# A change to a kernel

A Trainium2 kernel in raw Bass. Each change is traced through the code before it is run; then its result is given, and at the end why.

## The inputs

From the reference program:

~~~python
kernel_name = 'mk_xattn_ffn_d1_seqx_r4_475a6a'
~~~

The reference program's inputs, by name, type and shape:

~~~text
x: float32 [2, 512, 512]
ctx_2048: float32 [2, 1024, 512]
L0_xattn_q_w: float32 [512, 512]
L0_xattn_q_b: float32 [512]
L0_xattn_k_w: float32 [512, 512]
L0_xattn_k_b: float32 [512]
L0_xattn_v_w: float32 [512, 512]
L0_xattn_v_b: float32 [512]
L0_xattn_k_img_w: float32 [512, 512]
L0_xattn_k_img_b: float32 [512]
L0_xattn_v_img_w: float32 [512, 512]
L0_xattn_v_img_b: float32 [512]
L0_xattn_o_w: float32 [512, 512]
L0_xattn_o_b: float32 [512]
L0_xattn_norm_q_w: float32 [512]
L0_xattn_norm_k_w: float32 [512]
L0_xattn_norm_k_img_w: float32 [512]
L0_ffn_in_gamma: float32 [512]
L0_ffn_in_beta: float32 [512]
L0_ffn_agg_w: float32 [512, 512]
L0_ffn_agg_b: float32 [512]
L0_ffn_pn_gamma: float32 [512]
L0_ffn_pn_beta: float32 [512]
L0_ffn_d1_w: float32 [512, 2048]
L0_ffn_d1_b: float32 [2048]
L0_ffn_d2_w: float32 [2048, 512]
L0_ffn_d2_b: float32 [512]
L0_ffn_bc_w: float32 [512, 512]
L0_ffn_bc_b: float32 [512]
L0_ffn_gate_w: float32 [512, 512]
L0_ffn_gate_b: float32 [512]
L0_ffn_out_gamma: float32 [512]
L0_ffn_out_beta: float32 [512]
~~~

## The kernel

This version passes the check below. Parts that the changes do not touch are left out, as marked.

~~~python
from contextlib import ExitStack
import numpy as np
import concourse.bass as bass
from concourse import mybir
F32 = mybir.dt.float32
F32R = mybir.dt.float32r
ALU = mybir.AluOpType
ACT = mybir.ActivationFunctionType
AX = mybir.AxisListType
P = 128
D = 512
KC = D // P
NB = 2
TOK = 512
KEYS = 1024
IMG = 257
IMG_CHUNK = IMG // P
NH = 16
HD = D // NH
HPG = P // HD
NG = NH // HPG
QH = TOK // 2
NU = 2 * NB * NG
CH = KEYS // P
PAIRS = 6
NP = 2
XS = 6
F_EVERY = 3
LEAD = 4
HID = 2048
K_STEPS = 4
CHUNKS = 1
EPS_LN = 1e-5
EPS = 1e-6
SCALE = 1.0 / float(np.sqrt(np.float32(HD)))
COLS = ['L0_xattn_q_b', 'L0_xattn_k_b', 'L0_xattn_k_img_b', 'L0_xattn_norm_q_w', 'L0_xattn_norm_k_w',
        'L0_xattn_norm_k_img_w', 'L0_xattn_v_b', 'L0_xattn_v_img_b', 'L0_ffn_in_gamma', 'L0_ffn_in_beta',
        'L0_ffn_pn_gamma', 'L0_ffn_pn_beta']
QB, KB, KIB, NQ, NK, NKI, VB, VIB, ING, INB, PNG, PNB = range(len(COLS))
ROWS = ['L0_xattn_o_b', 'L0_ffn_gate_b', 'L0_ffn_out_gamma', 'L0_ffn_out_beta']
R_O, R_GATE, R_OG, R_OB = range(4)
def make_plan():
    plan = []
    add = lambda *e: plan.append(e)
    def proj(tile):
        kind = TILES[tile]
        for oc in range(KC):
            for piece in range(2 if kind[0] == 'k' and kind[2] == 0 else 1):
                add('proj', tile, oc, piece)
    def v(b, chunks):
        for c in chunks:
            add('v', b, c)
            if c == IMG_CHUNK:
                add('vimg', b)
            add('vstore', b, c)
# ... lines 56 to 102 left out
    ahead = 8 + LEAD
    extra = {}
    def at(step, *e):
        extra.setdefault(step, []).append(e)
    def closed(s):
        while any((s + n + ahead) % 8 == 1 for n in range(1, KC // CHUNKS)):
            s += 1
        return s
# ... lines 111 to 120 left out
    for k in range(K_STEPS):
# ... lines 122 to 124 left out
        for kc in range(KC):
            at(s + kc // CHUNKS, 'ch_d1', k, kc)
        s += KC // CHUNKS
        at(s, 'ch_gelu', k)
        at(s + 1, 'ch_hT', k)
        s = closed(s + 2)
        for m in range(KC):
            at(s + m // CHUNKS, 'ch_d2', k, m)
        s += KC // CHUNKS
        at(s, 'ch_sum', k)
        if k < K_STEPS - 1:
            at(s, 'ch_stat', 3 + k)
        s += 1
    at(s, 'ch_turn', 1 + K_STEPS)
    at(s + 1, 'ch_bc')
    at(s + 2, 'ch_spread', 0)
    at(s + 2, 'ch_spread', 1)
    s += 3
    at(s, 'res2')
    for f in range(8):
        if f >= 6:
            s = max(s, 8 * NU)
        while (s + 4 + ahead) % 8 == 1 and s + 4 < 8 * NU:
            s += 1
        at(s, 'f_stat', f)
        at(s + 1, 'f_norm', f)
        at(s + 2, 'f_turn', f)
        at(s + 3, 'f_gate', f, 0)
        at(s + 4, 'f_gate', f, 1)
        at(s + 5, 'f_exp', f)
        at(s + 6, 'f_sig', f)
        at(s + 8, 'f_stat2', f)
        at(s + 9, 'f_out', f)
        s += F_EVERY
    cut = {s for s, es in extra.items() for e in es if e[0] in ('ch_d1', 'ch_d2', 'f_gate') and e[2] > 0
           and not any(x[:2] == e[:2] and x[2] == 0 for x in es)}
    for k in range(4):
        s = 8 * NG * (k + 1) + (1 if k < 3 else 0)
        for n in range(2):
            while s in cut:
                s += 1
            extra.setdefault(s, []).insert(n if k == 3 else 0, ('o', k, n))
            s += 1 if k < 3 else 0
    for t in range(ahead):
        add('S1', t)
    last = max(max(extra), 8 * NU)
    for r in range(last + 1):
        if r < 8 * NU:
            add('S2', r)
            if r % 8 == 0 and r > 0 and r // 8 + 2 < NU:
                add('load', r // 8 + 2)
            if r % 8 == 1 and r // 8 + 1 < NU and r > 8:
                add('load_v', r // 8 + 1)
        if 1 <= r <= 8 * NU:
            add('PV', r - 1)
            if r % 8 == 0:
                add('attn', r // 8 - 1)
        t = r + ahead
        if t % 8 == 1 and t // 8 <= NU:
            add('shift', t // 8 - 1)
        if r < 12:
            add('late', r)
        for e in extra.get(r, []):
            plan.append(e)
        if t < 8 * NU:
            add('S1', t)
        if t % 8 == 0 and t <= 8 * NU:
            add('logs', t // 8 - 1)
    first = [i for i, e in enumerate(plan) if e == ('S1', 8)][0]
    plan.insert(first + 1, ('logs', 0))
    first = [i for i, e in enumerate(plan) if e == ('S1', 9)][0]
    plan.insert(first + 1, ('shift', 0))
    return plan
TILES = [('q', 1), ('q', 0), ('k', 0, 0), ('k', 0, 1), ('k', 1, 0), ('k', 1, 1)]
SPLITS = ['wq', 'wki', 'wk', 'c00', 'c01', 'wvi', 'wv', 'c10', 'c11']
JOBS = {'xT': 'dve', 'proj': 'act', 'sumsq': 'act', 'v': 'act', 'vimg': 'act', 'shift': 'dve', 'o': 'dve',
        'ch_turn': 'dve', 'ch_agg': 'dve', 'ch_d1': 'dve', 'ch_hT': 'dve', 'ch_d2': 'dve', 'ch_sum': 'dve',
        'ch_bc': 'dve', 'ch_spread': 'dve', 'f_turn': 'act', 'f_gate': 'dve'}
PV_BANK = 6
SHARED_BANK = 7
def build(nc, T, out):
    plan = make_plan()
    jobs = [e for e in plan if e[0] in JOBS and not (e[0] in ('ch_d1', 'ch_d2') and e[2] < KC - 1)
            and not (e[0] == 'f_gate' and e[2] == 0)]
    for n, e in enumerate(plan):
        if e[0] in ('ch_d1', 'ch_d2', 'f_gate') and e[2] == 0:
            end = plan.index((e[0], e[1], 1 if e[0] == 'f_gate' else KC - 1))
            within = [x for x in plan[n:end] if x[0] in JOBS and x[:2] != e[:2]]
            assert not within, within
    job_at = {e: n for n, e in enumerate(jobs)}
    n_first = next(n for n, e in enumerate(jobs) if e[0] == 'shift')
    bank_of = [n % 8 if n < n_first else SHARED_BANK for n in range(len(jobs))]
    def emptied(n):
        eng = JOBS[jobs[n][0]]
        return eng, sum(JOBS[e[0]] == eng for e in jobs[:n + 1])
    def before_in_bank(bank, n):
        return max((m for m in range(n) if bank_of[m] == bank), default=None)
    def pieces(tile):
        kind = TILES[tile]
        if kind[0] == 'q':
            return [('wq', 0, 512, 0, 512, QB, None)]
        if kind[2] == 1:
            return [('wk', 0, 512, 0, 512, KB, NK)]
        return [('wki', 0, IMG + 1, 0, IMG, KIB, NKI), ('wk', IMG - 1, 512, IMG, 512, KB, NK)]
    def unit(u):
        k = u // NG
        return 1 - k // NB, k % NB, u % NG
    def pair_slot(u, j):
        n = 2 * u + j // 2
        return n % PAIRS, j % 2, n // PAIRS
    ctx = ExitStack()
    with ctx:
        base = (nc.sbuf_base + 63) // 64 * 64
        KB_ = 1024
        def sb(name, shape, dt, off):
            return nc.alloc_sbuf_tensor_at(name, shape, dt, offset=base + int(off))
        kst = sb("kst", [P, PAIRS, 2, KEYS], F32R, 0)
        qst = sb("qst", [P, PAIRS, 2, QH], F32R, 48 * KB_)
        o = 60 * KB_
        colp = sb("colp", [P, len(COLS), KC], F32, o); o += 256
        rows = sb("rows", [P, 4, D], F32, o); o += 8 * KB_
        chrow = sb("chrow", [P, D], F32, o); o += 2 * KB_
        d1b = sb("d1b", [P, D], F32, o)
# ... lines 248 to 301 left out
        xTt = sb("xTt", [P, 2, KC, P], F32, arena + 8 * KB_)
        zt = sb("zt", [P, 3, D], F32, arena + 12 * KB_)
        attT = sb("attT", [P, NG, QH], F32, rest + 17 * KB_)
        bcb1 = sb("bcb1", [P, D], F32, rest + 21 * KB_)
        x2s = sb("x2s", [P, XS, D], F32, rest + 23 * KB_)
        def residual(f):
            return x2s[:, f, :] if f < XS else x2e[:, f - XS, :]
        psum = ctx.enter_context(nc.psum_tensor("psum", [P, 8, 512], F32))
        score1 = psum[:, 0:4, :].rearrange("p (a b) n -> p a (b n)", a=2)
        score2 = psum[:, 4:6, :].rearrange("p b n -> p (b n)")
        kscr = nc.dram_tensor("kscr", (2, NB, D, KEYS), F32).ap()
        qscr = nc.dram_tensor("qscr", (2, 2, D, NB * QH), F32).ap()
        vscr = nc.dram_tensor("vscr", (NB, CH, P, D), F32).ap()
        def sem(name):
            return ctx.enter_context(nc.semaphore(name))
# ... lines 317 to 326 left out
        job_done = sem("job_done")
        emptied_by = {'act': sem("emptied_by_act"), 'dve': sem("emptied_by_dve")}
# ... lines 329 to 336 left out
        max_done = sem("max_done")
        exp1_done = sem("exp1_done")
        ln_done = sem("ln_done")
        negc_done = sem("negc_done")
# ... lines 341 to 343 left out
        pv_done = sem("pv_done")
        attn_done = sem("attn_done")
        act_order = sem("act_order")
        dve_order = sem("dve_order")
        pool_order = sem("pool_order")
        qw_ready = sem("qw_ready")
        ones_ready = sem("ones_ready")
        res_loaded = sem("res_loaded")
        res_ready = sem("res_ready")
        late_loaded = {n: sem("loaded_" + n) for n in ('wo', 'wg', 'agg', 'd1', 'd2', 'bc')}
        chx_zero = sem("chx_zero")
        row_loaded = sem("row_loaded")
        ch_stats = sem("ch_stats")
        ch_rstd = sem("ch_rstd")
        ch_norm = sem("ch_norm")
        gelu_in = sem("gelu_in")
        gelu_done = sem("gelu_done")
        tb_ready = sem("tb_ready")
        f_stats = sem("f_stats")
        f_rstd = sem("f_rstd")
        x2n_done = sem("x2n_done")
        z_ready = sem("z_ready")
        z_exp = sem("z_exp")
        z_clamped = sem("z_clamped")
        gate_done = sem("gate_done")
        mix_done = sem("mix_done")
        x2b_ready = sem("x2b_ready")
        out_ready = sem("out_ready")
        out_stored = sem("out_stored")
        pieces_before = [sum(len(pieces(t)) for t in range(n)) * KC for n in range(7)]
        f_stat_count = {e: n + 1 for n, e in enumerate(e for e in plan if e[0] in ('f_stat', 'f_stat2'))}
        def stores_of(tiles):
            return 16 * (4 * tiles // 2)
        n_const = 4 + 3 + 4 + 2
        i_split = {n: i for i, n in enumerate(SPLITS)}
        tok_of = {('k', 0, 0): 'c00', ('k', 0, 1): 'c01', ('k', 1, 0): 'c10', ('k', 1, 1): 'c11'}
        def last_job(test):
            return max(n for n, e in enumerate(jobs) if test(e))
        split_after = {
            'c00': last_job(lambda e: e[0] == 'proj' and e[1] == 0),
            'c01': last_job(lambda e: e[0] == 'proj' and e[1] == 1),
            'wvi': last_job(lambda e: e[0] == 'proj' and e[1] == 1),
            'c10': last_job(lambda e: e[0] in ('v', 'vimg') and e[1] == 0 and (e[0] == 'vimg' or e[2] < 4)),
            'c11': last_job(lambda e: e[0] == 'v' and e[1] == 0),
        }
        last_k = last_job(lambda e: e[0] == 'proj')
        last_v = last_job(lambda e: e[0] == 'v')
        block = ctx.enter_context(nc.Block())
        @block.sync
        def _(sp):
            x_t = T['x'].rearrange("b (q p) d -> p b q d", p=P)
            def load_raw(i):
                name = SPLITS[i]
                if name[0] == 'w':
                    src = T[name].rearrange("(k p) n -> p k n", p=P)
                else:
                    c0 = int(name[1]) * KEYS + int(name[2]) * 512
                    src = T['ctxT'].rearrange("(k p) n -> p k n", p=P)[:, :, c0:c0 + 512]
                sp.dma_start(raw[:, i % 2], src).then_inc(raw_loaded[i % 2], 16)
# ... lines 403 to 409 left out
            def split(i):
                if i + 2 < len(SPLITS):
                    sp.wait_ge(lo_done, i + 1)
                    load_raw(i + 2)
            def norm(tile):
                kind = TILES[tile]
                for oc in range(KC):
                    n = KC * tile + oc
                    if kind[0] == 'q':
                        dst = qscr[:, kind[1], oc * P:(oc + 1) * P, :]
                    else:
                        dst = kscr[:, kind[1], oc * P:(oc + 1) * P, 512 * kind[2]:512 * kind[2] + 512]
                    sp.wait_ge(norm_done, n + 1)
                    sp.dma_start(dst.rearrange("s p n -> p s n"), hl[:, n % 2].bitcast(F32)).then_inc(hl_stored[n % 2], 16)
            def vstore(b, c):
                i = CH * b + c
                n = job_at[('vimg', b)] if c == IMG_CHUNK else job_at[('v', b, c)]
                sp.wait_ge(emptied_by['act'], emptied(n)[1])
                sp.dma_start(vscr[b, c], vbuf[:, i % 2, :]).then_inc(v_stored[i % 2], 16)
            def load(u):
                h, b, g = unit(u)
                if u == 0:
# ... lines 432 to 435 left out
                    sp.wait_ge(job_done, job_at[('xT', 0, 3)] + 1)
                    sp.wait_ge(lo_done, len(SPLITS))
                if u == 2:
                    for s in range(2):
# ... lines 440 to 455 left out
            def load_v(u):
                h, b, g = unit(u)
                if u == 0:
                    for s in range(2):
                        sp.wait_ge(v_stored[s], 16 * CH)
                    sp.wait_ge(job_done, last_k + 1)
                if u >= 2:
                    sp.wait_ge(pv_done, 8 * (u - 1))
                sp.dma_start(vring[:, u % 2], vscr[b, :, :, P * g:P * (g + 1)].rearrange("c p n -> p c n")).then_inc(v_loaded[u % 2], 16)
            def shift(u):
                sp.wait_ge(emptied_by['dve'], emptied(job_at[('shift', u)])[1])
                slot = pair_slot(u, 0)[0]
                for part in range(2):
                    row = 96 + 2 * part
                    sp.dma_start(qst[row:row + 2, slot:slot + 2].rearrange("s a b n -> s (a b) n").bitcast(F32),
                                 crow[:, part, :].bitcast(F32)).then_inc(shift_loaded[u % 2], 16)
            def ch_row():
                sp.wait_ge(emptied_by['dve'], emptied(job_at[('o', 1, 1)])[1])
                sp.wait_ge(chx_zero, 1)
                for b in range(NB):
                    sp.dma_start(chx[b:b + 1, :], x2s[P - 1:P, 2 * b + 1, :]).then_inc(row_loaded, 16)
            def f_out(f):
                h, b, _ = unit(NG * (f // 2))
                sp.wait_ge(out_ready, f + 1)
                sp.dma_start(out.rearrange("b (q p) d -> b q p d", p=P)[b, 2 * h + f % 2], residual(f))\
                  .then_inc(out_stored, 16)
            steps = {'split': split, 'norm': norm, 'vstore': vstore, 'load': load, 'load_v': load_v, 'shift': shift,
                     'ch_row': ch_row, 'f_out': f_out}
            for e in plan:
                if e[0] in steps:
                    steps[e[0]](*e[1:])
            sp.wait_ge(out_stored, 16 * 8)
        @block.tensor
        def _(pe):
            def open_bank(n):
                m = before_in_bank(bank_of[n], n)
                if m is not None:
                    eng, count = emptied(m)
                    pe.wait_ge(emptied_by[eng], count)
                return psum[:, bank_of[n], :]
            def xT(h, n):
                job = job_at[('xT', h, n)]
                ps = open_bank(job)
                if job == 0:
                    pe.wait_ge(const_loaded, 16 * n_const)
                pe.wait_ge(xn_done, 4 * (1 - h) + n + 1)
                for kc in range(KC):
                    mm = pe.transpose(ps[:, kc * P:(kc + 1) * P], xin[:, 4 * h + n, kc * P:(kc + 1) * P], ident[:, :])
                mm.then_inc(job_done, 1)
            def three_passes(ps, left, right):
                for kc in range(KC):
                    for a, b in ((0, 0), (0, 1), (1, 0)):
                        mm = pe.matmul(ps, left(a, kc), right(b, kc), start=(kc == 0 and a + b == 0), stop=(kc == KC - 1 and a == 1))
                return mm
            def proj(tile, oc, piece):
                kind = TILES[tile]
                w, c0, c1 = pieces(tile)[piece][:3]
                job = job_at[('proj', tile, oc, piece)]
                ps = open_bank(job)
                if oc == 0 and piece == 0:
                    if kind[0] == 'q':
                        pe.wait_ge(emptied_by['dve'], emptied(job_at[('xT', kind[1], 3)])[1])
                        pe.wait_ge(lo_done, i_split['wq'] + 1)
                    else:
                        pe.wait_ge(lo_done, max(i_split[tok_of[kind]], i_split['wk']) + 1)
                x = token_parts[1 - kind[1] if kind[0] == 'q' else kind[2]]
                wt = w_parts[w]
                three_passes(ps[:, 0:c1 - c0], lambda a, kc: wt[:, a, kc, oc * P:(oc + 1) * P],
                             lambda a, kc: x[:, a, kc, c0:c1]).then_inc(job_done, 1)
            def sumsq(tile):
                ps = open_bank(job_at[('sumsq', tile)])
                if tile == 0:
                    pe.wait_ge(ones_ready, 1)
                pe.wait_ge(sumsq_added, tile + 1)
                pe.matmul(ps, inv_d[:, :].to_broadcast([P, P]), ssum[:, :], start=True, stop=True).then_inc(job_done, 1)
            def v_job(job, b, c, w):
                ps = open_bank(job)
                pe.wait_ge(lo_done, i_split[w] + 1)
                pe.wait_ge(lo_done, i_split[f"c{b}{c // 4}"] + 1)
                x = token_parts[c // 4]
                wt = w_parts[w]
                t0 = (c % 4) * P
                three_passes(ps, lambda a, kc: x[:, a, kc, t0:t0 + P], lambda a, kc: wt[:, a, kc, :]).then_inc(job_done, 1)
            def v(b, c):
                v_job(job_at[('v', b, c)], b, c, 'wvi' if c < IMG_CHUNK else 'wv')
            def vimg(b):
                v_job(job_at[('vimg', b)], b, IMG_CHUNK, 'wvi')
            def bank_before_attention(bank):
                eng, count = emptied(before_in_bank(bank, n_first))
                pe.wait_ge(emptied_by[eng], count)
            def S1(t):
                u, s = t // 8, t % 8
                j, qt = s // 2, s % 2
# ... lines 549 to 554 left out
                else:
                    pe.wait_ge(exp1_done, t - 1)
                for half in range(2):
                    mm = pe.matmul(score1[:, t % 2, half * 512:(half + 1) * 512], qst[0:96, slot, jj, qt * P:(qt + 1) * P],
# ... lines 559 to 575 left out
            def PV(r):
# ... lines 577 to 584 left out
                for j in range(HPG):
                    mm = pe.matmul(psum[32 * j:32 * j + 32, PV_BANK, 0:QH], vring[:, u % 2, c, 32 * j:32 * j + 32],
                                   prob[:, r % NP, j * QH:(j + 1) * QH], start=(c == 0), stop=(c == 7))
                mm.then_inc(pv_done, 1)
            def shift(u):
                ps = open_bank(job_at[('shift', u)])
                pe.wait_ge(negc_done, u + 1)
                for qt in range(2):
                    mm = pe.transpose(ps[0:8, qt * P:(qt + 1) * P], negc[:, u % 2, qt * 8:qt * 8 + 8], ident[:, :])
                mm.then_inc(job_done, 1)
            def o(k, n):
                ps = open_bank(job_at[('o', k, n)])
                pe.wait_ge(attn_done, NG * (k + 1))
                if k == 0:
                    pe.wait_ge(late_loaded['wo'], 16)
                for g in range(NG):
                    mm = pe.matmul(ps, attT[:, g, n * P:(n + 1) * P], wo[:, g, :], start=(g == 0), stop=(g == NG - 1))
                mm.then_inc(job_done, 1)
            def ch_turn(i):
                ps = open_bank(job_at[('ch_turn', i)])
                src = chx
                if i == 1 + K_STEPS:
                    pe.wait_ge(emptied_by['dve'], emptied(job_at[('ch_sum', K_STEPS - 1)])[1])
                    src = th
                else:
                    pe.wait_ge(ch_norm, i + 2)
                for kc in range(KC):
                    mm = pe.transpose(ps[:, kc * 32:(kc + 1) * 32], src[:, kc * P:(kc + 1) * P], ident[0:32, 0:32])
                mm.then_inc(job_done, 1)
            def thin(ps, w):
                for kc in range(KC):
                    mm = pe.matmul(ps[0:32, :], tT[:, kc, :], w[:, kc, :], start=(kc == 0), stop=(kc == KC - 1))
                mm.then_inc(job_done, 1)
            def ch_agg():
                ps = open_bank(job_at[('ch_agg',)])
                pe.wait_ge(late_loaded['agg'], 16)
                thin(ps, aggbc)
            def ch_d1(k, kc):
                ps = psum[:, SHARED_BANK, :]
                if kc == 0:
                    open_bank(job_at[('ch_d1', k, KC - 1)])
                    if k == 0:
                        pe.wait_ge(late_loaded['d1'], 64)
                for j in range(4):
                    mm = pe.matmul(ps[32 * j:32 * j + 32, :], tT[:, kc, :], d1[:, kc, 512 * j:512 * (j + 1)],
                                   start=(kc == 0), stop=(kc == KC - 1))
                if kc == KC - 1:
                    mm.then_inc(job_done, 1)
            def ch_hT(k):
                ps = open_bank(job_at[('ch_hT', k)])
                pe.wait_ge(gelu_done, k + 1)
                for m in range(4):
                    mm = pe.transpose(ps[:, m * P:(m + 1) * P], hb[:, m * P:(m + 1) * P], ident[:, :])
                mm.then_inc(job_done, 1)
            def ch_d2(k, j):
                ps = psum[:, SHARED_BANK, :]
                if j == 0:
                    open_bank(job_at[('ch_d2', k, KC - 1)])
                    if k == 0:
                        pe.wait_ge(late_loaded['d2'], 64)
                for m in range(4):
                    mm = pe.matmul(ps[32 * m:32 * m + 32, :], hT[:, m, 32 * j:32 * j + 32], d2[:, 4 * j + m, :],
                                   start=(j == 0), stop=(j == 3))
                if j == KC - 1:
                    mm.then_inc(job_done, 1)
            def ch_sum(k):
                ps = open_bank(job_at[('ch_sum', k)])
                pe.matmul(ps[0:32, :], sel[:, :], hb[:, :], start=True, stop=True).then_inc(job_done, 1)
            def ch_bc():
                ps = open_bank(job_at[('ch_bc',)])
                pe.wait_ge(late_loaded['bc'], 16)
                thin(ps, aggbc)
            def ch_spread(b):
                ps = open_bank(job_at[('ch_spread', b)])
                pe.wait_ge(emptied_by['dve'], emptied(job_at[('ch_bc',)])[1])
                pe.matmul(ps, ident[0:32, b:b + 1].to_broadcast([32, P]), chx[:, :], start=True, stop=True).then_inc(job_done, 1)
            def f_turn(f):
                ps = open_bank(job_at[('f_turn', f)])
                pe.wait_ge(x2n_done, f + 1)
                for kc in range(KC):
                    mm = pe.transpose(ps[:, kc * P:(kc + 1) * P], x2n[:, f % 2, kc * P:(kc + 1) * P], ident[:, :])
                mm.then_inc(job_done, 1)
            def f_gate(f, half):
                ps = psum[:, SHARED_BANK, :]
                if half == 0:
                    open_bank(job_at[('f_gate', f, 1)])
                    if f == 0:
                        pe.wait_ge(late_loaded['wg'], 16)
                for kc in (2 * half, 2 * half + 1):
                    mm = pe.matmul(ps, xTt[:, f % 2, kc, :], wg[:, kc, :], start=(kc == 0), stop=(kc == KC - 1))
                if half == 1:
                    mm.then_inc(job_done, 1)
            steps = {'xT': xT, 'proj': proj, 'sumsq': sumsq, 'v': v, 'vimg': vimg, 'S1': S1, 'S2': S2, 'PV': PV,
                     'shift': shift, 'o': o, 'ch_turn': ch_turn, 'ch_agg': ch_agg, 'ch_d1': ch_d1, 'ch_hT': ch_hT,
                     'ch_d2': ch_d2, 'ch_sum': ch_sum, 'ch_bc': ch_bc, 'ch_spread': ch_spread, 'f_turn': f_turn,
                     'f_gate': f_gate}
            for e in plan:
                if e[0] in steps:
                    steps[e[0]](*e[1:])
        @block.scalar
        def _(act):
            for dst, src in ((colp[:], T['cols']), (ident[:, :], T['ident']), (sel[:, :], T['sel'])):
                act.dma_start(dst, src).then_inc(const_loaded, 16)
            act.dma_start(ind_in[:, :], T['ind']).then_inc(const_loaded, 16)
            for i, n in enumerate(('d2_b', 'agg_b', 'bc_b')):
                act.dma_start(chrow[32 * i:32 * i + 32, :], T[n].partition_broadcast(32)).then_inc(const_loaded, 16)
            for j in range(4):
                act.dma_start(d1b[32 * j:32 * j + 32, :], T['d1_b'][512 * j:512 * (j + 1)].partition_broadcast(32)).then_inc(const_loaded, 16)
            act.dma_start(rows[:, 0:2, :], T['rows'][0:2].partition_broadcast(P)).then_inc(const_loaded, 16)
            act.dma_start(rows[:, 2:4, :], T['rows'][2:4].partition_broadcast(P)).then_inc(const_loaded, 16)
            links = [0]
            def link(ins):
                links[0] += 1
                ins.then_inc(act_order, 1)
                act.wait_ge(act_order, links[0])
            def rstd(dst, var, eps):
                link(act.activation(dst, var, ACT.Ln, bias=eps))
                return act.activation(dst, dst, ACT.Exp, scale=-0.5)
            def split(i):
                name = SPLITS[i]
                act.wait_ge(raw_loaded[i % 2], 16 * (i // 2 + 1))
                if name in split_after:
                    act.wait_ge(job_done, split_after[name] + 1)
                dst = w_parts[name] if name[0] == 'w' else token_parts[int(name[2])]
                act.activation(dst[:, 0], raw[:, i % 2], ACT.Copy).then_inc(hi_done, 1)
            def xstat(h):
                act.wait_ge(x_mean, 2 - h)
                rstd(rs[:, 4 * h:4 * h + 4], mv[:, 4 * h:4 * h + 4, 1], epsln[:, 0:1]).then_inc(x_rstd, 1)
            def proj(tile, oc, piece):
                _, c0, _, k0, k1, bias, _ = pieces(tile)[piece]
                job = job_at[('proj', tile, oc, piece)]
                if oc == 0 and piece == 0:
                    if tile >= 1:
                        act.wait_ge(sumsq_added, tile)
                    if tile == 0:
                        act.wait_ge(ind_ready, 1)
                if tile >= 2 and piece == 0:
                    act.wait_ge(norm_done, KC * (tile - 2) + oc + 1)
                act.wait_ge(job_done, job + 1)
                src = psum[:, bank_of[job], k0 - c0:k1 - c0]
                b = colp[:, bias, oc:oc + 1]
                act.activation(raw4[:, tile % 2, oc, k0:k1], src, ACT.Identity, bias=b)
                act.activation(sq4[:, oc, k0:k1], src, ACT.Square, bias=b).then_inc(emptied_by['act'], 1)
            def sumsq(tile):
                job = job_at[('sumsq', tile)]
                if tile >= 2:
                    act.wait_ge(norm_done, KC * (tile - 1))
                act.wait_ge(job_done, job + 1)
                r = rt[:, tile % 2, :]
                n = emptied(job)[1]
                act.activation(r, psum[:, bank_of[job], :], ACT.Ln, bias=epsf[:, 0:1]).then_inc(emptied_by['act'], 1)
                act.wait_ge(emptied_by['act'], n)
                act.activation(r, r, ACT.Exp, scale=-0.5).then_inc(rms_done, 1)
            def v(b, c):
                i = CH * b + c
                job = job_at[('v', b, c)]
                if i >= 2:
                    act.wait_ge(v_stored[i % 2], 16 * (i // 2))
                act.wait_ge(job_done, job + 1)
                act.copy(vbuf[:, i % 2, :], psum[:, bank_of[job], :]).then_inc(emptied_by['act'], 1)
            def vimg(b):
                job = job_at[('vimg', b)]
                act.wait_ge(emptied_by['act'], emptied(job_at[('v', b, IMG_CHUNK)])[1])
                act.wait_ge(job_done, job + 1)
                act.copy(vbuf[0:1, (CH * b + IMG_CHUNK) % 2, :], psum[0:1, bank_of[job], :]).then_inc(emptied_by['act'], 1)
            def exp1(t):
                u, s = t // 8, t % 8
                j, qt = s // 2, s % 2
                act.wait_ge(max_done, t + 1)
                for st, (k0, k1) in enumerate(((0, IMG), (IMG, KEYS))):
                    col = qt * 8 + st * 4 + j
                    s1 = score1[:, t % 2, k0:k1]
                    ins = act.activation(s1, s1, ACT.Exp, bias=negm[:, u % 2, col:col + 1], accum_out=esum[:, u % 2, col:col + 1])
                ins.then_inc(exp1_done, 1)
            def S1(t):
                if t >= 1:
                    exp1(t - 1)
                if t == 8 * NU - 1:
                    exp1(t)
            def S2(r):
                act.wait_ge(s2_done, r + 1)
                if r >= NP:
                    act.wait_ge(pv_done, r - NP + 1)
                act.activation(prob[:, r % NP, :], score2, ACT.Exp).then_inc(exp2_done, 1)
            def logs(u):
                act.wait_ge(exp1_done, 8 * (u + 1))
                act.activation(lnl[:, u % 2, :], esum[:, u % 2, :], ACT.Ln).then_inc(ln_done, 1)
            def ch_stat(i):
                act.wait_ge(ch_stats, i + 1)
                rstd(crs[0:32, :], cmv[0:32, 1:2], (epsln if i == 0 else epsf)[0:32, 0:1]).then_inc(ch_rstd, 1)
            def ch_gelu(k):
                act.wait_ge(gelu_in, k + 1)
                act.activation(hb[:, :], hb[:, :], ACT.Gelu).then_inc(gelu_done, 1)
                act.preload_act_table_set("natural_log_exp_and_others")
            def f_stat(f):
                act.wait_ge(f_stats, f_stat_count[('f_stat', f)])
                rstd(frs[:, f % 2, 0:1], fmv[:, f % 2, 0, 1:2], epsln[:, 0:1]).then_inc(f_rstd, 1)
            def f_turn(f):
                job = job_at[('f_turn', f)]
                act.wait_ge(job_done, job + 1)
                act.copy(xTt[:, f % 2].rearrange("p k n -> p (k n)"), psum[:, bank_of[job], :]).then_inc(emptied_by['act'], 1)
            def f_exp(f):
                z = zt[:, f % 3, :]
                act.wait_ge(z_ready, f + 1)
                act.activation(z, z, ACT.Exp, scale=-1.0).then_inc(z_exp, 1)
            def f_sig(f):
                z = zt[:, f % 3, :]
                act.wait_ge(z_clamped, f + 1)
                link(act.activation(z, z, ACT.Ln, bias=1.0))
                act.activation(z, z, ACT.Exp, scale=-1.0).then_inc(gate_done, 1)
            def f_stat2(f):
                act.wait_ge(f_stats, f_stat_count[('f_stat2', f)])
                rstd(frs[:, f % 2, 1:2], fmv[:, f % 2, 1, 1:2], epsf[:, 0:1]).then_inc(f_rstd, 1)
            act.preload_act_table_set("natural_log_exp_and_others")
            act.wait_ge(ones_ready, 1)
            act.wait_ge(const_loaded, 16 * n_const)
            steps = {'split': split, 'xstat': xstat, 'proj': proj, 'sumsq': sumsq, 'v': v, 'vimg': vimg, 'S1': S1,
                     'S2': S2, 'logs': logs, 'ch_stat': ch_stat, 'ch_gelu': ch_gelu, 'f_stat': f_stat, 'f_turn': f_turn,
                     'f_exp': f_exp, 'f_sig': f_sig, 'f_stat2': f_stat2}
            for e in plan:
                if e[0] in steps:
                    steps[e[0]](*e[1:])
        @block.vector
        def _(dve):
            links = [0]
            def link(ins):
                links[0] += 1
                ins.then_inc(dve_order, 1)
                dve.wait_ge(dve_order, links[0])
            dve.memset(epsln[:, :], EPS_LN)
            dve.memset(epsf[:, :], EPS)
            dve.memset(inv_d[:, :], 1.0 / D).then_inc(ones_ready, 1)
            dve.wait_ge(const_loaded, 16 * n_const)
            dve.tensor_copy(ind[:, :], ind_in[:, :]).then_inc(ind_ready, 1)
            dve.tensor_scalar(qw[:, :], colp[:, NQ, :], SCALE, None, ALU.mult)
            dve.tensor_tensor(vbias[:, :], colp[:, VB, :], colp[:, VIB, :], ALU.add).then_inc(qw_ready, 1)
            def stats(src, st, mean_var):
                link(dve.bn_stats(st, src))
                return dve.bn_aggr(mean_var, st)
            def split(i):
                name = SPLITS[i]
                dst = w_parts[name] if name[0] == 'w' else token_parts[int(name[2])]
                dve.wait_ge(hi_done, i + 1)
                dve.tensor_tensor(dst[:, 1], raw[:, i % 2], dst[:, 0], ALU.subtract).then_inc(lo_done, 1)
            def xstat(h):
                dve.wait_ge(x_loaded[h], 32)
                for n in range(4):
                    dve.bn_stats(bst[:, 4 * h + n, :], xin[:, 4 * h + n, :]).then_inc(dve_order, 1)
                links[0] += 4
                dve.wait_ge(dve_order, links[0])
                for n in range(4):
                    ins = dve.bn_aggr(mv[:, 4 * h + n, :], bst[:, 4 * h + n, :])
                ins.then_inc(x_mean, 1)
            def xnorm(h):
                dve.wait_ge(x_mean, 2 - h)
                dve.wait_ge(x_rstd, 2 - h)
                for n in range(4):
                    i = 4 * h + n
                    dve.tensor_scalar(xin[:, i, :], xin[:, i, :], mv[:, i, 0:1], rs[:, i:i + 1], ALU.subtract, ALU.mult)\
                       .then_inc(xn_done, 1)
            def xT(h, n):
                job = job_at[('xT', h, n)]
                dve.wait_ge(job_done, job + 1)
                src = psum[:, bank_of[job], :].rearrange("p (k n) -> p k n", k=KC)
                dst = token_parts[1 - h]
                cols = slice(n * P, (n + 1) * P)
                link(dve.tensor_copy(dst[:, 0, :, cols], src))
                dve.tensor_tensor(dst[:, 1, :, cols], src, dst[:, 0, :, cols], ALU.subtract).then_inc(emptied_by['dve'], 1)
            def norm(tile):
                kind = TILES[tile]
                dve.wait_ge(rms_done, tile + 1)
                for oc in range(KC):
                    n = KC * tile + oc
                    x = raw4[:, tile % 2, oc, :]
                    for _, _, _, k0, k1, _, w in pieces(tile):
                        wcol = qw[:, oc:oc + 1] if w is None else colp[:, w, oc:oc + 1]
                        ins = dve.scalar_tensor_tensor(x[:, k0:k1], x[:, k0:k1], wcol, rt[:, tile % 2, k0:k1], ALU.mult, ALU.mult)
                    link(ins)
# ... lines 863 to 865 left out
                    dve.tensor_tensor(hl[:, n % 2, 1, :], x, hl[:, n % 2, 0, :], ALU.subtract).then_inc(norm_done, 1)
            def S1(t):
                u, s = t // 8, t % 8
                j, qt = s // 2, s % 2
                dve.wait_ge(s1_done, t + 1)
                for st, (k0, k1) in enumerate(((0, IMG), (IMG, KEYS))):
                    col = qt * 8 + st * 4 + j
                    ins = dve.tensor_reduce(negm[:, u % 2, col:col + 1], score1[:, t % 2, k0:k1], AX.X, ALU.max, negate=True)
                ins.then_inc(max_done, 1)
            def attn(u):
                g = u % NG
                dve.wait_ge(pv_done, 8 * (u + 1))
                if u >= NG and g == 0:
                    dve.wait_ge(job_done, job_at[('o', u // NG - 1, 1)] + 1)
                dve.tensor_scalar(attT[:, g, :], psum[:, PV_BANK, 0:QH], vbias[:, g:g + 1], None, ALU.add).then_inc(attn_done, 1)
            def shift(u):
                job = job_at[('shift', u)]
                dve.wait_ge(ln_done, u + 1)
                dve.wait_ge(max_done, 8 * (u + 1))
                dve.tensor_tensor(negc[:, u % 2, :], negm[:, u % 2, :], lnl[:, u % 2, :], ALU.subtract).then_inc(negc_done, 1)
                if u >= 1:
                    dve.wait_ge(shift_loaded[(u - 1) % 2], 16 * 2 * ((u + 1) // 2))
                dve.wait_ge(job_done, job + 1)
                src = psum[0:8, bank_of[job], 0:QH]
                link(dve.tensor_copy(crow[:, 0, :], src))
                dve.tensor_tensor(crow[:, 1, :], src, crow[:, 0, :], ALU.subtract).then_inc(emptied_by['dve'], 1)
            def o(k, n):
                job = job_at[('o', k, n)]
                f = 2 * k + n
                dve.wait_ge(res_ready, f + 1)
                dve.wait_ge(job_done, job + 1)
                dve.tensor_tensor(residual(f), psum[:, bank_of[job], :], residual(f), ALU.add).then_inc(emptied_by['dve'], 1)
            def ch_stat(i):
                src = chx if i < 2 else th
                if i == 0:
                    dve.wait_ge(row_loaded, 32)
                elif i == 1:
                    dve.wait_ge(ch_norm, 1)
                else:
                    job = job_at[('ch_agg',)] if i == 2 else job_at[('ch_sum', i - 3)]
                    dve.wait_ge(emptied_by['dve'], emptied(job)[1])
                stats(src[:, :], cst[0:32, :], cmv[0:32, :]).then_inc(ch_stats, 1)
            def ch_ln(i):
                src = chx if i < 2 else th
                dve.wait_ge(ch_stats, i + 1)
                dve.wait_ge(ch_rstd, i + 1)
                dve.tensor_scalar(chx[:, :], src[:, :], cmv[0:32, 0:1], crs[0:32, 0:1], ALU.subtract, ALU.mult).then_inc(ch_norm, 1)
            def ch_turn(i):
                job = job_at[('ch_turn', i)]
                dve.wait_ge(job_done, job + 1)
                for kc in range(KC):
                    src = psum[:, bank_of[job], kc * 32:(kc + 1) * 32]
                    if i == 1 + K_STEPS:
                        ins = dve.tensor_copy(tT[:, kc, :], src)
                    else:
                        ga, be = (ING, INB) if i == 0 else (PNG, PNB)
                        ins = dve.tensor_scalar(tT[:, kc, :], src, colp[:, ga, kc:kc + 1], colp[:, be, kc:kc + 1], ALU.mult, ALU.add)
                ins.then_inc(emptied_by['dve'], 1)
            def ch_agg():
                job = job_at[('ch_agg',)]
                dve.wait_ge(job_done, job + 1)
                dve.tensor_tensor(th[:, :], psum[0:32, bank_of[job], :], chrow[32:64, :], ALU.add).then_inc(emptied_by['dve'], 1)
            def ch_d1(k, kc):
                if kc < KC - 1:
                    return
                job = job_at[('ch_d1', k, KC - 1)]
                dve.wait_ge(job_done, job + 1)
                dve.tensor_tensor(hb[:, :], psum[:, bank_of[job], :], d1b[:, :], ALU.add).then_inc(gelu_in, 1)
                dve.wait_ge(gelu_in, k + 1)
                dve.engine_nop().then_inc(emptied_by['dve'], 1)
            def ch_hT(k):
                job = job_at[('ch_hT', k)]
                dve.wait_ge(job_done, job + 1)
                dve.tensor_copy(hT[:].rearrange("p k n -> p (k n)"), psum[:, bank_of[job], :]).then_inc(emptied_by['dve'], 1)
            def ch_d2(k, j):
                if j < KC - 1:
                    return
                job = job_at[('ch_d2', k, KC - 1)]
                dve.wait_ge(job_done, job + 1)
                dve.tensor_copy(hb[:, :], psum[:, bank_of[job], :]).then_inc(emptied_by['dve'], 1)
            def ch_sum(k):
                job = job_at[('ch_sum', k)]
                dve.wait_ge(tb_ready, k + 1)
                dve.wait_ge(job_done, job + 1)
                dve.tensor_tensor(th[:, :], psum[0:32, bank_of[job], :], th[:, :], ALU.add).then_inc(emptied_by['dve'], 1)
            def ch_bc():
                job = job_at[('ch_bc',)]
                dve.wait_ge(job_done, job + 1)
                dve.tensor_tensor(chx[:, :], psum[0:32, bank_of[job], :], chrow[64:96, :], ALU.add).then_inc(emptied_by['dve'], 1)
            def ch_spread(b):
                job = job_at[('ch_spread', b)]
                dve.wait_ge(job_done, job + 1)
                dve.tensor_copy((bcb0, bcb1)[b][:, :], psum[:, bank_of[job], :]).then_inc(emptied_by['dve'], 1)
            def f_stat(f):
                dve.wait_ge(emptied_by['dve'], emptied(job_at[('o', f // 2, f % 2)])[1])
                stats(residual(f), fst[:, f % 2, 0, :], fmv[:, f % 2, 0, :]).then_inc(f_stats, 1)
            def f_norm(f):
                if f >= 2:
                    dve.wait_ge(mix_done, f - 1)
                dve.wait_ge(f_stats, f_stat_count[('f_stat', f)])
                dve.wait_ge(f_rstd, f_stat_count[('f_stat', f)])
                dve.tensor_scalar(x2n[:, f % 2, :], residual(f), fmv[:, f % 2, 0, 0:1], frs[:, f % 2, 0:1], ALU.subtract, ALU.mult)\
                   .then_inc(x2n_done, 1)
            def f_gate(f, half):
                if half == 0:
                    return
                job = job_at[('f_gate', f, 1)]
                if f >= 3:
                    dve.wait_ge(out_ready, f - 2)
                dve.wait_ge(job_done, job + 1)
                dve.tensor_tensor(zt[:, f % 3, :], psum[:, bank_of[job], :], rows[:, R_GATE, :], ALU.add).then_inc(z_ready, 1)
                dve.wait_ge(z_ready, f + 1)
                dve.engine_nop().then_inc(emptied_by['dve'], 1)
            def f_stat2(f):
                dve.wait_ge(mix_done, f + 1)
                stats(zt[:, f % 3, :], fst[:, f % 2, 1, :], fmv[:, f % 2, 1, :]).then_inc(f_stats, 1)
            def f_out(f):
                z = zt[:, f % 3, :]
                dve.wait_ge(f_stats, f_stat_count[('f_stat2', f)])
                dve.wait_ge(f_rstd, f_stat_count[('f_stat2', f)])
                dve.wait_ge(x2b_ready, f + 1)
                link(dve.tensor_scalar(z, z, fmv[:, f % 2, 1, 0:1], frs[:, f % 2, 1:2], ALU.subtract, ALU.mult))
                link(dve.tensor_tensor(z, z, rows[:, R_OG, :], ALU.mult))
                dve.tensor_tensor(residual(f), z, residual(f), ALU.add).then_inc(out_ready, 1)
            steps = {'split': split, 'xstat': xstat, 'xnorm': xnorm, 'xT': xT, 'norm': norm, 'S1': S1, 'attn': attn,
                     'shift': shift, 'o': o, 'ch_stat': ch_stat, 'ch_ln': ch_ln, 'ch_turn': ch_turn, 'ch_agg': ch_agg,
                     'ch_d1': ch_d1, 'ch_hT': ch_hT, 'ch_d2': ch_d2, 'ch_sum': ch_sum, 'ch_bc': ch_bc,
                     'ch_spread': ch_spread, 'f_stat': f_stat, 'f_norm': f_norm, 'f_gate': f_gate,
                     'f_stat2': f_stat2, 'f_out': f_out}
            for e in plan:
                if e[0] in steps:
                    steps[e[0]](*e[1:])
        @block.gpsimd
        def _(pool):
            links = [0]
            def link(ins):
                links[0] += 1
                ins.then_inc(pool_order, 1)
                pool.wait_ge(pool_order, links[0])
            def sumsq(tile):
                pool.wait_ge(emptied_by['act'], emptied(job_at[('proj', tile, KC - 1, len(pieces(tile)) - 1)])[1])
                if tile >= 1:
                    pool.wait_ge(job_done, job_at[('sumsq', tile - 1)] + 1)
                link(pool.tensor_tensor(ssum[:, :], sq4[:, 0, :], sq4[:, 1, :], ALU.add))
                link(pool.tensor_tensor(ssum[:, :], ssum[:, :], sq4[:, 2, :], ALU.add))
                pool.tensor_tensor(ssum[:, :], ssum[:, :], sq4[:, 3, :], ALU.add).then_inc(sumsq_added, 1)
            def load_res(f):
                h, b, _ = unit(NG * (f // 2))
                pool.dma_start(residual(f), T['x'][b, (2 * h + f % 2) * P:(2 * h + f % 2 + 1) * P, :]).then_inc(res_loaded, 16)
            def add_o_bias(f):
                pool.tensor_tensor(residual(f), residual(f), rows[:, R_O, :], ALU.add).then_inc(res_ready, 1)
            def res2():
                pool.wait_ge(job_done, job_at[('ch_d1', K_STEPS - 1, KC - 1)] + 1)
                for f in range(XS, 8):
                    load_res(f)
                pool.wait_ge(res_loaded, 16 * 8)
                for f in range(XS, 8):
                    add_o_bias(f)
            def phase2():
                pool.wait_ge(job_done, last_v + 1)
                for s in range(2):
                    pool.wait_ge(hl_stored[s], stores_of(6))
                    pool.wait_ge(v_stored[s], 16 * CH)
                pool.wait_ge(ind_placed, 16 * 2 * PAIRS)
                for f in range(XS):
                    load_res(f)
                pool.dma_start(wo[:], T['wo'].rearrange("(k p) n -> p k n", p=P)).then_inc(late_loaded['wo'], 16)
            def late(i):
                if i == 0:
                    pool.wait_ge(res_loaded, 16 * XS)
                    for f in range(XS):
                        add_o_bias(f)
                elif i == 1:
                    pool.dma_start(aggbc[:], T['agg'].rearrange("(k p) n -> p k n", p=P)).then_inc(late_loaded['agg'], 16)
                elif i == 2:
                    pool.dma_start(wg[:], T['wg'].rearrange("(k p) n -> p k n", p=P)).then_inc(late_loaded['wg'], 16)
                elif i < 7:
                    kc = i - 3
                    pool.dma_start(d1[:, kc, :], T['d1'][kc * P:(kc + 1) * P, :]).then_inc(late_loaded['d1'], 16)
                elif i < 11:
                    c = 4 * (i - 7)
                    pool.dma_start(d2[:, c:c + 4, :], T['d2'][c * P:(c + 4) * P, :].rearrange("(k p) n -> p k n", p=P))\
                        .then_inc(late_loaded['d2'], 16)
                else:
                    pool.wait_ge(max_done, 24)
                    pool.memset(chx[:, :], 0.0).then_inc(chx_zero, 1)
            def ch_d1(k, kc):
                if kc > 0:
                    return
                pool.wait_ge(ch_norm, 3 + k)
                pool.tensor_tensor(th[:, :], th[:, :], chrow[0:32, :], ALU.add).then_inc(tb_ready, 1)
            def ch_d2(k, j):
                if k == 0 and j == 0:
                    pool.dma_start(aggbc[:], T['bc'].rearrange("(k p) n -> p k n", p=P)).then_inc(late_loaded['bc'], 16)
            def f_norm(f):
                pool.wait_ge(x2n_done, f + 1)
                pool.tensor_tensor(residual(f), residual(f), rows[:, R_OB, :], ALU.add).then_inc(x2b_ready, 1)
            def f_exp(f):
                z = zt[:, f % 3, :]
                pool.wait_ge(z_exp, f + 1)
                pool.tensor_scalar(z, z, 1e18, 0.0, ALU.min, ALU.max).then_inc(z_clamped, 1)
            def f_sig(f):
                h, b, _ = unit(NG * (f // 2))
                z = zt[:, f % 3, :]
                pool.wait_ge(gate_done, f + 1)
                if f < 2:
                    pool.wait_ge(emptied_by['dve'], emptied(job_at[('ch_spread', 1)])[1])
                link(pool.tensor_tensor(z, z, (bcb0, bcb1)[b][:, :], ALU.mult))
                pool.tensor_tensor(z, z, x2n[:, f % 2, :], ALU.add).then_inc(mix_done, 1)
            steps = {'sumsq': sumsq, 'phase2': phase2, 'late': late, 'res2': res2, 'ch_d1': ch_d1, 'ch_d2': ch_d2, 'f_norm': f_norm,
                     'f_exp': f_exp, 'f_sig': f_sig}
            for e in plan:
                if e[0] in steps:
                    steps[e[0]](*e[1:])
def kernel(**inputs):
    import concourse.bacc as bacc
    from concourse.bass_utils import run_bass_kernel_spmd
    get = lambda n: np.asarray(inputs[n])
    eye = np.eye(P, dtype=np.float32)
    ind = np.zeros((4, KEYS), np.float32)
    ind[0::2, :IMG] = 1
    ind[1::2, IMG:] = 1
    host = {
        'x': get('x'),
        'ctxT': get('ctx_2048').reshape(NB * KEYS, D).T,
        'wq': get('L0_xattn_q_w').T, 'wk': get('L0_xattn_k_w').T, 'wki': get('L0_xattn_k_img_w').T,
        'wv': get('L0_xattn_v_w').T, 'wvi': get('L0_xattn_v_img_w').T, 'wo': get('L0_xattn_o_w').T,
        'wg': get('L0_ffn_gate_w'), 'agg': get('L0_ffn_agg_w'), 'bc': get('L0_ffn_bc_w'),
        'd1': get('L0_ffn_d1_w'), 'd2': get('L0_ffn_d2_w'),
        'cols': np.stack([get(n).reshape(KC, P).T for n in COLS], axis=1),
        'rows': np.stack([get(n) for n in ROWS]),
        'agg_b': get('L0_ffn_agg_b'), 'd2_b': get('L0_ffn_d2_b'), 'bc_b': get('L0_ffn_bc_b'),
        'd1_b': get('L0_ffn_d1_b'),
        'ident': eye, 'ind': ind, 'sel': np.tile(eye[:32, :32], (4, 1)),
# ... lines 1100 to 1102 left out
    T = {n: nc.dram_tensor(n, a.shape, F32, kind="ExternalInput").ap() for n, a in arrays.items()}
    out = nc.dram_tensor("out", (NB, TOK, D), F32, kind="ExternalOutput").ap()
# ... lines 1105 to 1108 left out
~~~

## The check

Each version is built for the chip and then run in the instruction-level simulator with its race detector on. The run must end, and the outputs must be finite and agree with the reference within bounds. A version can fail by a data race, a semaphore race, a deadlock, NaN or inf, wrong values, a read of memory that it has not written, or a refusal by the build. The simulator fills memory that was never written with NaN and refuses most reads of bytes that still belong to an earlier tile. The race detector takes semaphore waits and drains, with what follows from them, as order. Queue order serves between TensorE's matmuls and transposes, except in the row-tile case below; on another engine it does not order a compute instruction's write after an earlier compute instruction's read, whatever the distance. It also counts as data races, when nothing orders them, two engines on one PSUM bank and 32-partition quadrant, reads included; two matmuls from different row tiles of one tiling mode into one bank and quadrant; and two Pool instructions in which different Q7 cores both read or both write the same 16 partitions, the cores being counted from each operand's start partition. A wait on an engine's compute instruction covers its earlier compute instructions. Most reads of SBUF or PSUM bytes last written under another tensor's name are refused, padding included.

## Change 1, to the kernel above

~~~diff
--- before.py
+++ after.py
@@ -146,15 +146,9 @@
             s = max(s, 8 * NU)
         while (s + 4 + ahead) % 8 == 1 and s + 4 < 8 * NU:
             s += 1
-        at(s, 'f_stat', f)
-        at(s + 1, 'f_norm', f)
-        at(s + 2, 'f_turn', f)
-        at(s + 3, 'f_gate', f, 0)
-        at(s + 4, 'f_gate', f, 1)
-        at(s + 5, 'f_exp', f)
-        at(s + 6, 'f_sig', f)
-        at(s + 8, 'f_stat2', f)
-        at(s + 9, 'f_out', f)
+        for n, e in ((0, ('f_stat', f)), (1, ('f_norm', f)), (2, ('f_turn', f)), (3, ('f_gate', f, 0)), (4, ('f_gate', f, 1)),
+                     (5, ('f_exp', f)), (6, ('f_sig', f)), (8, ('f_stat2', f)), (9, ('f_out', f))):
+            extra.setdefault(s + n, []).insert(0, e)
         s += F_EVERY
     cut = {s for s, es in extra.items() for e in es if e[0] in ('ch_d1', 'ch_d2', 'f_gate') and e[2] > 0
            and not any(x[:2] == e[:2] and x[2] == 0 for x in es)}
@@ -214,6 +208,10 @@
     job_at = {e: n for n, e in enumerate(jobs)}
     n_first = next(n for n, e in enumerate(jobs) if e[0] == 'shift')
     bank_of = [n % 8 if n < n_first else SHARED_BANK for n in range(len(jobs))]
+    in_plan = {e: n for n, e in enumerate(plan)}
+    n_late = next(n for n, e in enumerate(jobs) if in_plan[e] > in_plan[('S1', 8 * NU - 1)] and e[0].startswith('f_'))
+    for n in range(n_late, len(jobs)):
+        bank_of[n] = (SHARED_BANK, 0, 1, 2, 3)[(n - n_late) % 5]
     def emptied(n):
         eng = JOBS[jobs[n][0]]
         return eng, sum(JOBS[e[0]] == eng for e in jobs[:n + 1])
@@ -364,7 +362,6 @@
         x2n_done = sem("x2n_done")
         z_ready = sem("z_ready")
         z_exp = sem("z_exp")
-        z_clamped = sem("z_clamped")
         gate_done = sem("gate_done")
         mix_done = sem("mix_done")
         x2b_ready = sem("x2b_ready")
@@ -489,7 +486,9 @@
         def _(pe):
             def open_bank(n):
                 m = before_in_bank(bank_of[n], n)
-                if m is not None:
+                if n >= n_late and bank_of[n] != SHARED_BANK and m < n_first:
+                    pe.wait_ge(exp1_done, 8 * NU)
+                elif m is not None:
                     eng, count = emptied(m)
                     pe.wait_ge(emptied_by[eng], count)
                 return psum[:, bank_of[n], :]
@@ -665,9 +664,10 @@
                     mm = pe.transpose(ps[:, kc * P:(kc + 1) * P], x2n[:, f % 2, kc * P:(kc + 1) * P], ident[:, :])
                 mm.then_inc(job_done, 1)
             def f_gate(f, half):
-                ps = psum[:, SHARED_BANK, :]
+                ps = psum[:, bank_of[job_at[('f_gate', f, 1)]], :]
                 if half == 0:
                     open_bank(job_at[('f_gate', f, 1)])
+                    pe.wait_ge(emptied_by['act'], emptied(job_at[('f_turn', f)])[1])
                     if f == 0:
                         pe.wait_ge(late_loaded['wg'], 16)
                 for kc in (2 * half, 2 * half + 1):
@@ -789,7 +789,7 @@
                 act.activation(z, z, ACT.Exp, scale=-1.0).then_inc(z_exp, 1)
             def f_sig(f):
                 z = zt[:, f % 3, :]
-                act.wait_ge(z_clamped, f + 1)
+                act.wait_ge(z_exp, f + 1)
                 link(act.activation(z, z, ACT.Ln, bias=1.0))
                 act.activation(z, z, ACT.Exp, scale=-1.0).then_inc(gate_done, 1)
             def f_stat2(f):
@@ -973,9 +973,10 @@
                 if f >= 3:
                     dve.wait_ge(out_ready, f - 2)
                 dve.wait_ge(job_done, job + 1)
-                dve.tensor_tensor(zt[:, f % 3, :], psum[:, bank_of[job], :], rows[:, R_GATE, :], ALU.add).then_inc(z_ready, 1)
-                dve.wait_ge(z_ready, f + 1)
-                dve.engine_nop().then_inc(emptied_by['dve'], 1)
+                z = zt[:, f % 3, :]
+                dve.tensor_tensor(z, psum[:, bank_of[job], :], rows[:, R_GATE, :], ALU.add).then_inc(emptied_by['dve'], 1)
+                dve.wait_ge(emptied_by['dve'], emptied(job)[1])
+                dve.tensor_scalar(z, z, -41.0, None, ALU.max).then_inc(z_ready, 1)
             def f_stat2(f):
                 dve.wait_ge(mix_done, f + 1)
                 stats(zt[:, f % 3, :], fst[:, f % 2, 1, :], fmv[:, f % 2, 1, :]).then_inc(f_stats, 1)
@@ -1060,10 +1061,6 @@
             def f_norm(f):
                 pool.wait_ge(x2n_done, f + 1)
                 pool.tensor_tensor(residual(f), residual(f), rows[:, R_OB, :], ALU.add).then_inc(x2b_ready, 1)
-            def f_exp(f):
-                z = zt[:, f % 3, :]
-                pool.wait_ge(z_exp, f + 1)
-                pool.tensor_scalar(z, z, 1e18, 0.0, ALU.min, ALU.max).then_inc(z_clamped, 1)
             def f_sig(f):
                 h, b, _ = unit(NG * (f // 2))
                 z = zt[:, f % 3, :]
@@ -1073,7 +1070,7 @@
                 link(pool.tensor_tensor(z, z, (bcb0, bcb1)[b][:, :], ALU.mult))
                 pool.tensor_tensor(z, z, x2n[:, f % 2, :], ALU.add).then_inc(mix_done, 1)
             steps = {'sumsq': sumsq, 'phase2': phase2, 'late': late, 'res2': res2, 'ch_d1': ch_d1, 'ch_d2': ch_d2, 'f_norm': f_norm,
-                     'f_exp': f_exp, 'f_sig': f_sig}
+                     'f_sig': f_sig}
             for e in plan:
                 if e[0] in steps:
                     steps[e[0]](*e[1:])
~~~

### Trace

1. The hunks, in order.
   - `make_plan`: the eight f-chains go in with `insert(0, e)` instead of being appended; step numbers are the same.
   - `build`: new `in_plan` and `n_late`; jobs from `n_late` on take banks 7, 0, 1, 2, 3 in turn.
   - Semaphore `z_clamped` is removed.
   - `open_bank`: late jobs whose bank was last used before attention wait `exp1_done >= 8 * NU` (128).
   - PE `f_gate`: bank taken from `bank_of`, plus a wait for f_turn's emptying by ACT.
   - ACT `f_sig`: waits on `z_exp`.
   - DVE `f_gate`: the add increments `emptied_by['dve']`, then an in-place max with -41 increments `z_ready`.
   - Pool: `f_exp` and its table entry are removed.

2. Plan order. With the usual gap of 3, the step at offset 9 of f=0 holds f_stat(3), f_gate(2,0), f_sig(1), f_out(0). Offset 8 holds f_turn(2), f_exp(1), f_stat2(0); offset 7 holds f_norm(2), f_gate(1,1). Can a job fall between the two gate halves and trip `assert not within`? After f_gate(f,0) in its step come only entries of older chains, at offsets 6 and up, none of them jobs. Ahead of f_gate(f,1) in the next step stand f_norm or f_stat of f+1, also no jobs. `o` still avoids `cut`, and the loop on `(s + 4 + ahead) % 8 == 1` still keeps `shift` away. The assertion holds.

3. Does `o` stay ahead of the f_stat that waits for it? `o` is inserted after the f loop, at index 0 (k<3) or n (k=3), so o(3,0) and o(3,1) lead their step. The steps themselves are as before, so f_stat(6) at step 128 or later follows o(3,0) on DVE. For f=0, f_stat now precedes `res2`, but `res2` is a Pool entry and f_stat is not one, so no queue is reversed.

4. Cycles between queues under the new order, middle trip f=2.
   - DVE f_norm(2) needs `mix_done >= 1`, from f_sig(0) one step earlier, and f_stat(2)'s rstd, issued by ACT one step earlier.
   - ACT f_turn(2) needs PE f_turn(2), which needs that f_norm.
   - f_exp(1) needs DVE f_gate(1,1) from the step before.
   - f_stat2(0) needs Pool f_sig(0), two steps earlier.

   These dependencies point to earlier steps, or to the same or an earlier entry of the same step. `f_stat_count` is computed from the plan, so a gap that puts f_stat(f+2) ahead of f_stat2(f) renumbers ACT and DVE alike.

5. `n_late`. `ahead = 8 + LEAD` = 12, so S1(127) is emitted at r = 115, after that step's extras. The first f_ job after it is at r ≥ 116 and keeps bank 7. If it is an f_gate job whose half 0 stood at r = 115, both halves read `bank_of` of the same job, so both use bank 7. The chain's ch_ jobs, of which ch_d1 and ch_d2 name `SHARED_BANK` directly, all precede f=0 because s only grows. Lines 111-120 and 122-124 are left out, so the exact step of f=0 is not known; nothing here depends on it.

6. Jobs other than f_ would be late only if they came after n_late's job: shift(15), at t = 129, r = 117, and o(3,0), o(3,1). PE takes their bank through `open_bank` and DVE reads `psum[..., bank_of[job], ...]`. Both sides agree.

7. First late use of banks 0 to 3. Example: job n_late+1 in bank 0, whose `m` is a pre-attention job. The wait is `exp1_done >= 128`. ACT's exp1(127) is issued at S1(127) by `if t == 8 * NU - 1`, and it waits `max_done >= 128`, so the DVE max reads and the ACT exps of score1 are both finished. No later S1 exists; score2 uses banks 4 and 5, PV uses bank 6. So no engine touches banks 0 to 3 behind this wait. Can it hang? exp1(127) needs S1(127), which PE issued earlier. shift(15) needs `negc_done`, from DVE's shift(15), which waits for `ln_done` from logs(15), emitted at r = 116; a PE wait on exp1 does not stand before anything exp1 needs.

8. Later rounds: job n_late+5 takes bank 7, and its `m` is n_late; n_late+6 has m = n_late+1, at least `n_first`, so it waits for the emptying count. One increment per job in plan order on each emptying engine keeps `emptied` right, including the changed f_gate, whose add gives exactly one.

9. Orders that the single bank used to give. f_gate used to wait for f_turn's ACT copy through bank 7; the diff's `pe.wait_ge(emptied_by['act'], ...)` now orders xTt's write before the matmul read. For reuse, ACT writes xTt[f%2] after `job_done` of f_turn(f), and PE issued f_gate(f-2) before that; PSUM writes complete in program order on TensorE, as the Trainium skill says on its PSUM page, and a wait covers earlier instructions. x2n[f%2] is rewritten after `mix_done >= f-1`, which through gate_done, z_exp and z_ready follows PE's f_turn(f-2). Nothing is lost.

10. DVE f_gate neighbours. The add writes z; `dve.wait_ge(emptied_by['dve'], emptied(job)[1])` comes before the in-place max, which satisfies the Vector engine page's warning that the DRAIN does not protect a same-engine read-after-write. PSUM is read only by the add, with one PSUM input, so freeing the bank there is right. `tensor_scalar(..., -41.0, None, ALU.max)` has the form already used for `qw`. ACT's f_exp waits `z_ready >= f+1`, now set by the max.

11. ACT f_sig: `z_exp >= f+1` waits for its own Exp, so the Ln's in-place read is ordered, and `link` orders the second Exp. Is the dropped clamp a source of inf? exp(41) ≈ 6.4e17, below the old cap of 1e18, so Ln stays within its earlier range. At large positive z, Exp goes to 0 and Ln(1) = 0, gate 1. sigmoid below -41 is about 1e-18: no visible error.

12. Pool without f_exp: f_sig waits `gate_done`, which follows every earlier writer of z. No remaining line waits on or increments `z_clamped`. All Pool operands in f_norm and f_sig start at partition 0, so each core keeps to its own partitions.

13. Reuse of small DVE tiles under the new order: f_stat(f+2) writes fst[f%2,0] after f_norm(f) waited `f_stats` for the old bn_aggr; the new bn_aggr writes fmv after `link` on bn_stats, covering f_norm's read. ACT's frs write follows `f_stats`, covering f_norm's read as well. zt[f%3] keeps `out_ready >= f - 2`, and f_out(f-3) precedes f_gate(f,1) in the plan.

14. Weighing: no fault was found. The riskiest new access is a late job writing score banks 0 to 3, closed by `pe.wait_ge(exp1_done, 8 * NU)`; next is the xTt read by f_gate, closed by the added ACT wait. The forecast is a pass, with residual doubt over the left-out plan lines.

Verdict before the run: it passes the check (chance of passing: 90 in 100).

### Result

The version passed the check.

## Why change 1 passed

A near version failed with a data race:

~~~text
RaceCondition: Single-core race (core 0)
WRITE(xTt_108) without proper synchronization with prior op READ(xTt_108) which is PE instruction #2085, but this WRITE is only synchronized with PE instructions through #2076.
Prior Instruction I-3296 :  PE Matmult wait:S[loaded_wg]>=16 out=[dt.float32@psum_set:[[4096, 128], [1, 512]]] in=[dt.float32@wg_97_set:[[2048, 128], [1, 512]], dt.float32@xTt_108_set:[[1024, 128], [1, 128]]] start_tensor_calc=True stop_tensor_calc=False tile_size=(128, 128) tile_position=(0, 0) 
[cut]
~~~

From that version to this one:

~~~diff
--- before.py
+++ after.py
@@ -30,5 +30,5 @@
 HID = 2048
 K_STEPS = 4
-CHUNKS = 2
+CHUNKS = 1
 EPS_LN = 1e-5
 EPS = 1e-6
@@ -668,4 +668,5 @@
                 if half == 0:
                     open_bank(job_at[('f_gate', f, 1)])
+                    pe.wait_ge(emptied_by['act'], emptied(job_at[('f_turn', f)])[1])
                     if f == 0:
                         pe.wait_ge(late_loaded['wg'], 16)
~~~

With f_turn and f_gate in different banks, the riskiest spot is `xTt`: ACT writes it in f_turn and TensorE reads it in f_gate. In the kernel before the change, every such job sat in bank 7. There `open_bank` made f_gate wait for the emptying of the bank's previous job, so f_turn's ACT copy was always done. With `(SHARED_BANK, 0, 1, 2, 3)[(n - n_late) % 5]` a late f_gate gets another bank, and `open_bank` waits only for that bank's former user, or for `exp1_done` of 128. ACT issues that last exp1 earlier than the late f_turn copies, so it does not cover them. The order now rests on `pe.wait_ge(emptied_by['act'], emptied(job_at[('f_turn', f)])[1])`.

The near version lacked that line; it also had `CHUNKS = 2`, which in the printed code moves plan steps and orders no access to `xTt`. Its message names as the read the f_gate matmul that waits `loaded_wg`, so f=0's first. The write is likely f_turn(0)'s ACT copy, ordered only after PE #2076, while the read is #2085; the message does not print the writer.

The deciding rule is the skill's: engines run independently and order across them needs a semaphore. The bank order that had supplied it is in the code. That the missing wait would give stale `xTt` on a chip is not run.

The trace in hindsight. Step 9 decided it: it saw that "f_gate used to wait for f_turn's ACT copy through bank 7" and named the added wait as its replacement; step 14 ranked that access second, and the near run shows that it was the one that breaks. Step 5 left open where f=0 starts, which lines left out decide. The pass settles that doubt for this plan: neither the `within` assertion nor f_stat waiting for `o` failed. It also settles, in the simulator, that reuse of banks 0 to 3 behind `exp1_done` 128 is ordered.

To carry over. When jobs that shared one PSUM bank are spread over several, list each SBUF tile whose write and read were ordered only through the bank's emptying wait. Check that a wait of its own now stands before the read.
